# A change to a kernel

A Trainium2 kernel in raw Bass. Each change is traced through the code before it is run; then its result is given, and at the end why.

## The inputs

From the reference program:

~~~python
kernel_name = 'mk_gnn_preln_d2_gnn_r32_376f50'
~~~

The reference program's inputs, by name, type and shape:

~~~text
x: float32 [50000, 128]
src: int32 [25000]
dst: int32 [25000]
edge_attr_64: float32 [25000, 64]
L0_gnn_W_embed: float32 [128, 128]
L0_gnn_a_src: float32 [4, 32]
L0_gnn_a_dst: float32 [4, 32]
L0_gnn_W_lin: float32 [128, 128]
L0_gnn_bias: float32 [128]
L1_gnn_W1: float32 [320, 128]
L1_gnn_b1: float32 [128]
L1_gnn_W2: float32 [128, 128]
L1_gnn_b2: float32 [128]
L1_gnn_Wa: float32 [64, 1]
L1_gnn_ba: float32 [1]
~~~

## The kernel

This version passes the check below. Parts that the changes do not touch are left out, as marked.

~~~python
from contextlib import ExitStack
import concourse.bass as bass
from concourse import mybir
F32 = mybir.dt.float32
BF16 = mybir.dt.bfloat16
I32 = mybir.dt.int32
ALU = mybir.AluOpType
ACT = mybir.ActivationFunctionType
AX_X = mybir.AxisListType.X
P = 128
D = 128
HEADS = 4
HD = D // HEADS
COLS_PER_IT = 4
ROWS = 8
NODES_PER_IT = P * ROWS
SLOPE = 0.2
EPS = 1e-5
BIG = 3.0e38
def gnn_program(nc, x, src, dst, bond, w_embed, a_src, a_dst, w_lin, bias0, w1, b1, w2, b2, wa, ba, out):
    N = x.shape[0]
    E = src.shape[0]
    BOND = bond.shape[1]
    COLS = -(-E // P)
    COLS += -COLS % COLS_PER_IT
    ITS = COLS // COLS_PER_IT
    FULL = E // COLS
    TAIL = E - FULL * COLS
    LAST = FULL
    assert FULL == P - 1 and 0 < TAIL < COLS and ITS % 2 == 1
# ... lines 31 to 36 left out
    x1 = nc.dram_tensor("x1_rows", (N, D), F32, kind="Internal").ap()
    ranked = nc.dram_tensor("ranked_edges", (P * COLS, 2), I32, kind="Internal").ap()
    spill = nc.dram_tensor("base_rows", (P, COLS * D), F32, kind="Internal").ap()
    ctx = ExitStack()
    with ctx:
        def sb(name, shape, dt=F32):
            return ctx.enter_context(nc.sbuf_tensor(name, shape, dt))
        def sem(name):
            return ctx.enter_context(nc.semaphore(name))
        ps = [ctx.enter_context(nc.psum_tensor(f"bank{i}", [P, 512], F32)) for i in range(8)]
        G4 = COLS_PER_IT
        H = sb("H", [P, COLS * D])
        BD = sb("BD", [P, COLS * BOND])
        XE = sb("XE", [P, 2, COLS_PER_IT, 2, D])
        XN = sb("XN", [P, 2, ROWS, D])
        R = sb("R", [P, 16, D])
        TS = sb("TS", [P, 2, 512])
        O = sb("O", [P, 2, ROWS, D])
        BS = sb("BS", [P, 2, COLS_PER_IT, D])
        key0i = BD[:, 0:COLS].bitcast(I32)
        key1i = BD[:, COLS:2 * COLS].bitcast(I32)
        nexti = sb("nexti", [P, 1], I32)
        gidx0 = BD[:, 12000:12000 + 2 * COLS].bitcast(I32).rearrange("p (j s) -> p j s", s=2)
        gidx = sb("gidx", [P, COLS, 2], I32)
        sidx = sb("sidx", [P, COLS], I32)
        hidx = sb("hidx", [P, 1], I32)
        hend = sb("hend", [P, COLS])
        Rw = R[:, :, :].rearrange("p t d -> p (t d)")
        key0 = sb("key0", [P, COLS])
        key1 = sb("key1", [P, COLS])
        nextf = sb("nextf", [P, 1])
        same = sb("same", [P, COLS])
        nsame = sb("nsame", [P, COLS])
        hmask = sb("hmask", [P, COLS])
        bw = sb("bw", [P, COLS])
# ... lines 72 to 77 stand in the diff
        ltri = sb("ltri", [P, 2 * P])
        utri = sb("utri", [P, P])
        ones = R[:, 10, :]
        epsc = sb("epsc", [P, 1])
        spare = sb("spare", [P, G4])
        wes = sb("wes", [P, D + HEADS])
        wls = sb("wls", [P, D + HEADS])
        w1s = sb("w1s", [P, 3, D])
        w2s = sb("w2s", [P, D])
        abr = R[:, 8:10, :]
        wabr = sb("wabr", [P, BOND])
        babr = sb("babr", [P, 1])
        b1c = sb("b1c", [P, 1])
        brow = TS[0:1, 0, 0:2 * D].rearrange("p (n d) -> p n d", n=2)
        b3 = sb("b3", [3, 2, 512], BF16)
        b3r = TS[0:1, 1, 256:512].bitcast(BF16)
        bt = TS[0:1, 1, 0:2 * D].rearrange("p (n d) -> p n d", n=2)
# ... lines 95 to 103 left out
        CH = 8
        NCH = P // CH
        count = BD[:, 512:512 + (2 * NCH + 1) * COLS].rearrange("p (n j) -> p n j", j=COLS)
        hit = BD[:, 8192:8192 + CH * COLS]
        lane = BD[:, 10240:10240 + COLS]
        left = BD[:, 10496:10496 + COLS]
        rank = BD[:, 10752:10752 + COLS].bitcast(I32)
        pairs = BD[:, 11008:11008 + 2 * COLS].bitcast(I32).rearrange("p (j s) -> p j s", s=2)
        rank1 = sb("rank1", [P, 1], I32)
        pair1 = sb("pair1", [P, 2], I32)
        unsorted = sb("unsorted", [P, 1], I32)
        down = sb("down", [P, 1])
        def col(j):
            return bass.ds(j * D, D)
        ld_idx, ld_w, ld_bd = sem("ld_idx"), sem("ld_w"), sem("ld_bd")
        pads_set, tri_init, consts, zeroed, wchain = (sem(n) for n in (
            "pads_set", "tri_init", "consts", "zeroed", "wchain"))
        (checked, summed, order_known, ld_all, ranks_ready, rank_copied, rank_go, ranked_out, ld_ranked, lanes_set, counted) = (
            sem(n) for n in ("checked", "summed", "order_known", "ld_all", "ranks_ready", "rank_copied", "rank_go", "ranked_out",
                             "ld_ranked", "lanes_set", "counted"))
        dummy_rows, b_parts, ld_b3 = sem("dummy_rows"), sem("b_parts"), sem("ld_b3")
        with nc.Block() as block:
            @block.sync
            def _(sp):
                sp.wait_ge(pads_set, 3)
                for t, a in ((key0i, dst), (key1i, src)):
                    sp.dma_start(t[0:FULL, :], a[0:FULL * COLS].rearrange("(p j) -> p j", j=COLS)).then_inc(ld_idx, 16)
                    sp.dma_start(t[LAST:P, 0:TAIL], a[FULL * COLS:E].rearrange("(p j) -> p j", p=1)).then_inc(ld_idx, 16)
                with nc.allow_non_contiguous_dma(reason="one key per partition"):
                    sp.dma_start(nexti[0:FULL - 1, :],
                                 dst[COLS:FULL * COLS].rearrange("(p j) -> p j", j=COLS)[:, 0:1]).then_inc(ld_idx, 16)
                    sp.dma_start(nexti[FULL - 1:FULL, :],
                                 dst[FULL * COLS:FULL * COLS + 1].rearrange("(p j) -> p j", p=1)).then_inc(ld_idx, 16)
                sp.wait_ge(order_known, 1)
                with sp.If(sp.value_load(unsorted[0:1, 0:1]) > 0):
                    sp.dma_start(H[:, 0:E].bitcast(I32), dst.rearrange("(o e) -> o e", o=1).to_broadcast([P, E])).then_inc(ld_all, 16)
# ... lines 140 to 146 left out
                part = [b3r[:, 0:2 * D], b3r[:, 2 * D:4 * D], TS[0:1, 0, 256:384].bitcast(BF16)]
                for n in range(3):
                    for layer in range(2):
                        c = 3 + layer
                        sp.dma_start(b3[n:n + 1, layer, 0:c * D].rearrange("p (c d) -> p c d", d=D),
                                     part[n][:, layer * D:(layer + 1) * D].unsqueeze(1).to_broadcast([1, c, D])).then_inc(ld_b3, 16)
                sp.wait_ge(zeroed, 1)
                for n in range(3):
                    sp.dma_start(out[N + n * P:N + (n + 1) * P, :], O[:, 0, 0, :]).then_inc(dummy_rows, 16)
            @block.scalar
            def _(act):
                act.dma_start(wes[:, 0:D], w_embed).then_inc(ld_w, 16)
                act.dma_start(wls[:, 0:D], w_lin).then_inc(ld_w, 16)
                act.dma_start(abr[:, 0, :], a_src.rearrange("(o h) d -> o (h d)", o=1).to_broadcast([P, D])).then_inc(ld_w, 16)
                act.dma_start(abr[:, 1, :], a_dst.rearrange("(o h) d -> o (h d)", o=1).to_broadcast([P, D])).then_inc(ld_w, 16)
                act.dma_start(w1s[:, 0, :], w1[0:D, :]).then_inc(ld_w, 16)
                act.dma_start(w1s[:, 1, :], w1[D:2 * D, :]).then_inc(ld_w, 16)
                act.dma_start(w1s[0:BOND, 2, :], w1[2 * D:2 * D + BOND, :]).then_inc(ld_w, 16)
                act.dma_start(w2s[:, :], w2).then_inc(ld_w, 16)
                act.dma_start(wabr[:, :], wa.rearrange("c o -> o c").to_broadcast([P, BOND])).then_inc(ld_w, 16)
                act.dma_start(babr[:, :], ba.rearrange("(o c) -> o c", o=1).to_broadcast([P, 1])).then_inc(ld_w, 16)
# ... lines 168 to 172 left out
            def _(pool):
                nc.gpsimd.memset(ones, 1.0).then_inc(tri_init, 1)
                pool.wait_ge(tri_init, 1)
                for t, pattern, mult, op in ((ident, [[-1, P]], 1, ALU.is_equal), (ltri[:, P:2 * P], [[-1, P]], 1, ALU.is_gt),
                                             (utri, [[1, P]], -1, ALU.is_gt)):
                    nc.gpsimd.affine_select(out=t[:, 0:P], in_=ones, compare_op=op, fill=0.0, base=0,
                                            pattern=pattern, channel_multiplier=mult).then_inc(consts, 1)
# ... lines 180 to 185 left out
                with pool.If(pool.value_load(unsorted[0:1, 0:1]) > 0):
                    lim = pool.to_reg(P * COLS - 1)
                    pool.wait_ge(ranks_ready, 1)
                    with pool.Fori(0, COLS) as j:
                        nc.gpsimd.tensor_copy(rank1[:, :], rank[:, bass.ds(j, 1)]).then_inc(rank_copied, 1)
                        nc.gpsimd.tensor_copy(pair1[:, :], pairs[:, bass.ds(j, 1), :].rearrange("p o s -> p (o s)")).then_inc(rank_copied, 1)
                        pool.wait_ge(rank_copied, 2 * j + 2)
                        pool.sem_inc(rank_go, 1)
                        pool.indirect_dma_start(ranked, bass.IndirectOffsetOnAxis(rank1[:, 0:1], 0), pair1[:, :], None,
                                                bounds_check=lim, oob_is_err=True).then_inc(ranked_out, 16)
# ... lines 196 to 198 left out
            def _(pe):
                pe.wait_ge(consts, 4)
                pe.wait_ge(checked, 1)
                nc.tensor.matmul(ps[0][:, 0:1], ltri[:, 0:P], down[:, :], start=True, stop=True).then_inc(summed, 1)
            @block.vector
            def _(dve):
                links = [0]
                def link(ins):
                    links[0] += 1
                    ins.then_inc(wchain, 1)
                    dve.wait_ge(wchain, links[0])
# ... lines 210 to 224 left out
                nc.vector.tensor_reduce(down[:, :], Rw[:, 0:COLS], AX_X, ALU.max).then_inc(checked, 1)
# ... lines 226 to 229 left out
                nc.vector.tensor_copy(unsorted[:, :], ps[0][:, 0:1]).then_inc(order_known, 1)
                dve.wait_ge(order_known, 1)
                with dve.If(dve.value_load(unsorted[0:1, 0:1]) > 0):
                    chained = [0]
                    def chain(ins):
# ... lines 235 to 284 left out
                link(nc.vector.tensor_scalar(he, he, -far, far, ALU.mult, ALU.add))
                link(nc.vector.tensor_scalar(nextf[:, :], nextf[:, :], -far, far, ALU.mult, ALU.add))
                nc.vector.tensor_tensor(hidx[:, :], nextf[:, :], key0[:, 0:1], ALU.add)
                link(nc.vector.tensor_tensor(sidx[:, :], he, key0[:, :], ALU.add))
                dve.wait_ge(ld_w, 16 * 13)
                for k, res in ((0, wes[:, D:D + HEADS]), (1, wls[:, D:D + HEADS])):
                    link(nc.vector.tensor_tensor(R[:, k, :], wes[:, 0:D], abr[:, k, :], ALU.mult))
                    link(nc.vector.tensor_reduce(res, R[:, k, :].rearrange("p (h d) -> p h d", h=HEADS), AX_X, ALU.add))
                part = [b3r[:, n * 2 * D:(n + 1) * 2 * D].rearrange("p (n d) -> p n d", n=2) for n in range(2)]
                part.append(TS[0:1, 0, 256:384].bitcast(BF16).rearrange("p (n d) -> p n d", n=2))
# ... lines 295 to 303 left out
        def moments(link, par, n, done):
            link(nc.vector.tensor_tensor(sm[:, 0:n], st[:, 0:n, 1], st[:, 0:n, 4], ALU.subtract))
            nc.vector.tensor_tensor(sa[:, par, 0:n], st[:, 0:n, 1], st[:, 0:n, 4], ALU.add)
            nc.vector.tensor_tensor(sc[:, 0:n], st[:, 0:n, 2], st[:, 0:n, 5], ALU.add)
            link(nc.vector.tensor_tensor(sm[:, 0:n], sm[:, 0:n], sm[:, 0:n], ALU.mult))
            nc.vector.scalar_tensor_tensor(var[:, par, 0:n], sm[:, 0:n], D / 4.0, sc[:, 0:n], ALU.mult, ALU.add).then_inc(done, 1)
        def scales(link, par, n, done):
            link(nc.vector.reciprocal(rstd[:, par, 0:n], std[:, par, 0:n]))
            nc.vector.scalar_tensor_tensor(nmr[:, par, 0:n], sa[:, par, 0:n], -0.5, rstd[:, par, 0:n],
                                           ALU.mult, ALU.mult).then_inc(done, 1)
# ... lines 314 to 324 left out
        XE3 = BD[:, 0:3072].rearrange("p (u c s d) -> p u c s d", u=3, c=G4, s=2)
        XN3 = BD[:, 3072:6144].rearrange("p (u r d) -> p u r d", u=3, r=ROWS)
        O3 = BD[:, 6144:9216].rearrange("p (u r d) -> p u r d", u=3, r=ROWS)
        BS3 = BD[:, 9216:10752].rearrange("p (u c d) -> p u c d", u=3, c=G4)
        ld_xe = [[sem(f"l0_gathered{u}{c}") for c in range(G4)] for u in range(3)]
        ld_xn = [sem(f"l0_nodes{u}") for u in range(3)]
        st_o = [sem(f"l0_stored{u}") for u in range(3)]
        st_b = [sem(f"l0_spilled{u}") for u in range(3)]
        var_ready, std_ready, norm_ready, re_ready, rn_ready = (sem(n) for n in (
            "l0_var", "l0_std", "l0_norm", "l0_edge_rows", "l0_node_rows"))
        t_ready, ts_ready, mm_done, h_taken, out_taken, h_go = (sem(n) for n in (
            "l0_transposed", "l0_ts", "l0_products", "l0_h_taken", "l0_out_taken", "l0_h_go"))
        vchain, ix_ready, go = sem("l0_vchain"), sem("l0_ix"), sem("l0_go")
        psT, psA, psB = ps[0:2], ps[2:4], ps[4:6]
# ... lines 339 to 351 left out
        with nc.Block() as block:
            @block.gpsimd
            def _(pool):
                lim = pool.to_reg(N - 1)
                def gather(it, u, k, released):
                    nc.gpsimd.tensor_copy(ix3[:, u, :, :], gidx0[:, bass.ds(it * G4, G4), :]).then_inc(ix_ready, 1)
                    for c in range(G4):
# ... lines 359 to 362 left out
                        pool.sem_inc(go, 1)
                        for s in range(2):
                            pool.indirect_dma_start(XE3[:, u, c, s, :], None, x, bass.IndirectOffsetOnAxis(ix3[:, u, c, s:s + 1], 0),
                                                    bounds_check=lim, oob_is_err=False).then_inc(ld_xe[u][c], 16)
# ... lines 367 to 374 left out
            def _(sp):
                def load(it, u):
                    sp.dma_start(XN3[:, u, :, :], x[bass.ds(node0(it), NODES_PER_IT), :].rearrange("(p r) c -> p r c", r=ROWS)
                                 ).then_inc(ld_xn[u], 16)
                def body(it, u, k):
                    sp.wait_ge(out_taken, G4 * (it + 1))
                    if isinstance(it, int) and it == ITS - 1:
                        sp.wait_ge(st_o[(u + 2) % 3], 16 * (ITS // 3))
                    sp.dma_start(x1[bass.ds(node0(it), NODES_PER_IT), :].rearrange("(p r) c -> p r c", r=ROWS),
                                 O3[:, u, :, :]).then_inc(st_o[u], 16)
                    sp.dma_start(spill[:, bass.ds(it * G4 * D, G4 * D)],
                                 BS3[:, u, :, :].rearrange("p c d -> p (c d)")).then_inc(st_b[u], 16)
                    if upto(it, ITS - 4):
                        load(it + 3, u)
# ... lines 389 to 398 stand in the diff
                    n = [0]
                    def link(ins):
                        n[0] += 1
                        ins.then_inc(vchain, 1)
                        dve.wait_ge(vchain, base + n[0])
                    return link
                def measure(it, u, k, chunk, link):
# ... lines 406 to 415 left out
                def scale_edges(it, u, g):
                    if step_past(it, g, 4):
                        dve.wait_ge(t_ready, G4 * it + g - 3)
                    for s in range(g % 2, 2):
                        t = 4 * g + s
                        last = nc.vector.tensor_scalar(R[:, t, :], XE3[:, u, g, s, :], rstd[:, u, t:t + 1], nmr[:, u, t:t + 1],
                                                       ALU.mult, ALU.add)
                    last.then_inc(re_ready, 1)
                def take(it, u, k, g):
                    j = it * G4 + g
                    if g == 0 and past(k):
                        dve.wait_ge(st_o[u], 16 * k)
                        dve.wait_ge(st_b[u], 16 * k)
                    dve.wait_ge(mm_done, G4 * it + g + 1)
                    b = psB[g % 2]
                    nc.vector.tensor_tensor(BS3[:, u, g, :], b[:, 2 * D:3 * D], XE3[:, u, g, 1, :], ALU.add)
                    nc.vector.tensor_copy(Z[:, bass.ds(j, 1), :], b[:, 3 * D:3 * D + HEADS].rearrange("p (o h) -> p o h", o=1))
                    nc.vector.tensor_tensor(O3[:, u, 2 * g:2 * g + 2, :], b[:, 0:2 * D].rearrange("p (r c) -> p r c", r=2),
                                            XN3[:, u, 2 * g:2 * g + 2, :], ALU.add).then_inc(out_taken, 1)
# ... lines 435 to 468 left out
            def _(act):
                def take_h(it, g):
                    act.wait_ge(mm_done, G4 * it + g + 1)
                    act.sem_inc(h_go, 1)
                    nc.scalar.copy(H[:, col(it * G4 + g)], psA[g % 2][:, 0:D]).then_inc(h_taken, 1)
# ... lines 474 to 485 left out
                def body(it, u, k):
                    for g in range(G4):
# ... lines 488 to 490 left out
                        nc.scalar.activation(TS[:, g % 2, :], psT[g % 2][:, :], ACT.Relu).then_inc(ts_ready, 1)
# ... lines 492 to 513 left out
            def _(pe):
# ... lines 515 to 522 left out
                def product(it, g):
                    a, b, t = psA[g % 2], psB[g % 2], TS[:, g % 2, :]
# ... lines 525 to 527 left out
                    nc.tensor.matmul(b[:, 0:3 * D + HEADS], on3[:, :], b3[:, 0, 0:3 * D + HEADS], start=True, stop=False, skip_group_check=True)
                    pe.wait_ge(ts_ready, G4 * it + g + 1)
                    nc.tensor.matmul(a[:, 0:D], t[:, 0:D], wes[:, 0:D], start=True, stop=True, skip_group_check=True)
                    nc.tensor.matmul(b[:, 3 * D:3 * D + HEADS], t[:, 0:D], wes[:, D:D + HEADS], start=False, stop=False, skip_group_check=True)
                    nc.tensor.matmul(b[:, 2 * D:3 * D + HEADS], t[:, D:2 * D], wls[:, :], start=False, stop=False, skip_group_check=True)
# ... lines 533 to 535 left out
                    last.then_inc(mm_done, 1)
                def body(it, u, k):
                    for g in range(G4):
                        if g < G4 - 1:
                            flip(it, g + 1)
                        elif upto(it, ITS - 2):
                            flip(it + 1, 0)
                        product(it, g)
# ... lines 544 to 551 stand in the diff
        Nf = XN[:, :, :, :].rearrange("p u r d -> p (u r d)")
        CH = COLS * HEADS
        F = Rf[:, 0:CH].rearrange("p (j h) -> p j h", h=HEADS)
        Q = Rf[:, CH:2 * CH].rearrange("p (j h) -> p j h", h=HEADS)
        M = Of[:, 0:CH].rearrange("p (j h) -> p j h", h=HEADS)
        pen = Of[:, CH:CH + COLS]
# ... lines 558 to 569 stand in the diff
        carry_mask = Nf[:, 1408:1536]
        headrow = Nf[:, 1536:1664]
        tick = Nf[:, 1664:1665]
        bwork = TS[:, :, 0:G4 * BOND].rearrange("p u (c b) -> p u c b", b=BOND)
        zb = Nf[:, 1700:1700 + COLS]
        s_v, s_ready, s_pe, s_exp = (sem(n) for n in ("sm_chain", "sm_ends", "sm_rows", "sm_exp"))
        bd_pads = sem("bd_pads")
# ... lines 577 to 594 stand in the diff
                        last = nc.tensor.transpose(ps[3 * (r % 2) + q // 4][:, (q % 4) * P:(q % 4 + 1) * P],
                                                   c.to_broadcast([P, P]), ident[:, :])
                    last.then_inc(s_pe, 1)
            @block.scalar
            def _(act):
                act.wait_ge(s_exp, 1)
                nc.scalar.activation(Z[:, :, :], Z[:, :, :], ACT.Exp).then_inc(s_exp, 1)
            @block.vector
            def _(dve):
                links = [0]
                def link(ins):
# ... lines 606 to 663 stand in the diff
                link(nc.vector.scalar_tensor_tensor(carry_mask, keyr[:, 0:P], key0[:, COLS - 1:COLS], utri[:, :], ALU.is_equal, ALU.mult))
        ld_b = [sem("sc_base0"), sem("sc_base1")]
        sc_done = [sem("sc_done0"), sem("sc_done1")]
        (sc_rows, sc_run, sc_heads, sc_carry, sc_head_row, sc_chain, sc_bond, sc_ix, sc_go, sc_sig) = (sem("sc_" + n) for n in (
            "rows", "run", "heads", "carry", "head_row", "chain", "bond", "ix", "go", "sigmoid"))
        with nc.Block() as block:
            @block.sync
            def _(sp):
                def body(it, u, k):
                    if past(k):
                        sp.wait_ge(sc_rows, it - 1)
                    sp.dma_start(BS[:, u, :, :].rearrange("p c d -> p (c d)"), spill[:, bass.ds(it * G4 * D, G4 * D)]).then_inc(ld_b[u], 16)
# ... lines 676 to 681 stand in the diff
                    if c == 0:
                        dve.wait_ge(sc_rows, it + 1)
                    else:
                        need(v)
                    return mark(nc.vector.scalar_tensor_tensor(headrow, O[:, u, c, :], hend[:, bass.ds(it * G4 + c, 1)], headrow,
                                                               ALU.mult, ALU.add))
                def body(it, u, k):
                    n = [0]
# ... lines 690 to 695 left out
                    hv = H[:, bass.ds(it * G4 * D, G4 * D)]
                    pv = Z[:, bass.ds(it * G4, G4), :].rearrange("p j h -> p (j h)").unsqueeze(2).to_broadcast([P, G4 * HEADS, HD])
                    h3 = hv.rearrange("p (g d) -> p g d", d=HD)
                    v = mark(nc.vector.tensor_tensor(h3, h3, pv, ALU.mult))
                    w = bwork[:, u, :, :]
                    b = mark(nc.vector.tensor_tensor(w, BD[:, bass.ds(it * G4 * BOND, G4 * BOND)].rearrange("p (j c) -> p j c", c=BOND),
                                                     wabr[:, :].unsqueeze(1).to_broadcast([P, G4, BOND]), ALU.mult))
                    vh = None
                    for c in range(G4):
# ... lines 705 to 707 left out
                        before = col(j if isinstance(it, int) and j == 0 else j - 1)
                        need(v)
                        v = mark(nc.vector.scalar_tensor_tensor(H[:, col(j)], H[:, before], same[:, bass.ds(j, 1)], H[:, col(j)],
                                                                ALU.mult, ALU.add))
                        if c == 1:
                            need(b)
                            nc.vector.tensor_reduce(zb[:, bass.ds(it * G4, G4)], w, AX_X, ALU.add).then_inc(sc_bond, 1)
# ... lines 715 to 722 left out
                    nc.vector.tensor_tensor(O[:, u, 0:G4, :], hv.rearrange("p (c d) -> p c d", d=D), BS[:, u, :, :], ALU.add).then_inc(sc_rows, 1)
# ... lines 724 to 736 left out
                nc.vector.tensor_tensor(O[:, 0, ROWS - 1, :], headrow, ps[6][:, 0:D], ALU.add).then_inc(sc_head_row, 1)
            @block.tensor
            def _(pe):
                pe.wait_ge(sc_run, 1)
                nc.tensor.matmul(ps[6][:, 0:D], carry_mask, H[:, (COLS - 1) * D:COLS * D], start=True, stop=True).then_inc(sc_carry, 1)
# ... lines 742 to 747 left out
            def _(pool):
                lim = pool.to_reg(N - 1)
                def body(it, u, k):
                    if past(k):
                        pool.wait_ge(sc_done[u], 16 * G4 * k)
                    nc.gpsimd.tensor_copy(sx[:, u, :], sidx[:, bass.ds(it * G4, G4)]).then_inc(sc_ix, 1)
# ... lines 754 to 756 left out
                    for c in range(G4):
                        pool.indirect_dma_start(x1, bass.IndirectOffsetOnAxis(sx[:, u, c:c + 1], 0), O[:, u, c, :], None,
                                                bounds_check=lim, oob_is_err=False).then_inc(sc_done[u], 16)
                loop(pool, body)
                pool.wait_ge(sc_head_row, 1)
                pool.indirect_dma_start(x1, bass.IndirectOffsetOnAxis(hidx[:, 0:1], 0), O[:, 0, ROWS - 1, :], None,
                                        bounds_check=lim, oob_is_err=False).then_inc(sc_heads, 16)
                pool.wait_ge(sc_heads, 16)
                for u in range(2):
                    pool.wait_ge(sc_done[u], 16 * G4 * (ITS // 2 + 1 - u))
        XN4 = [XN[:, 0, :, :], XN[:, 1, :, :]] + [XE[:, u, :, :, :].rearrange("p c s d -> p (c s) d") for u in range(2)]
        R4 = [R[:, 0:ROWS, :], R[:, ROWS:2 * ROWS, :], O[:, 0, :, :], O[:, 1, :, :]]
        XD4 = [BS[:, 0, :, :], BS[:, 1, :, :]] + [TS[:, u, :].rearrange("p (c d) -> p c d", d=D) for u in range(2)]
        ld_n = [sem(f"dn_nodes{u}") for u in range(4)]
        ld_d = [sem(f"dn_gathered{u}") for u in range(4)]
        st_n = [sem(f"dn_stored{u}") for u in range(4)]
# ... lines 773 to 778 stand in the diff
            for it in range(4):
                body(it, it, 0)
            with eng.Fori(1, ITS // 4 - 1) as i:
                for u in range(4):
                    body(4 * i + u, u, i)
            for it in range(4 * (ITS // 4 - 1), ITS):
                body(it, it % 4, it // 4)
        with nc.Block() as block:
            @block.sync
            def _(sp):
                def load(it, u):
                    sp.dma_start(XN4[u], x1[bass.ds(node0(it), NODES_PER_IT), :].rearrange("(p r) c -> p r c", r=ROWS)).then_inc(ld_n[u], 16)
                def body(it, u, k):
                    sp.wait_ge(dn_out, it + 1)
                    if isinstance(it, int) and it == ITS - 1:
                        sp.wait_ge(st_n[(u + 3) % 4], 16 * (ITS // 4))
                    sp.dma_start(out[bass.ds(node0(it), NODES_PER_IT), :].rearrange("(p r) c -> p r c", r=ROWS), R4[u]).then_inc(st_n[u], 16)
# ... lines 796 to 803 left out
            def _(pool):
                lim = pool.to_reg(N - 1)
                def gather(it, u):
                    nc.gpsimd.tensor_copy(ix4[:, u, :], gidx[:, bass.ds(it * G4, G4), 1]).then_inc(dn_ix, 1)
                    pool.wait_ge(dn_ix, it + 1)
                    pool.sem_inc(dn_go, 1)
                    for c in range(G4):
                        pool.indirect_dma_start(XD4[u][:, c, :], None, x1, bass.IndirectOffsetOnAxis(ix4[:, u, c:c + 1], 0),
                                                bounds_check=lim, oob_is_err=False).then_inc(ld_d[u], 16)
                def body(it, u, k):
                    if upto(it, ITS - 5):
                        pool.wait_ge(dn_flip, it + 1)
                        gather(it + 4, u)
# ... lines 817 to 822 stand in the diff
                    n = [0]
                    def link(ins):
                        n[0] += 1
                        ins.then_inc(dn_chain, 1)
                        dve.wait_ge(dn_chain, base + n[0])
                    return link
                def measure(it, u, k, par, link):
                    dve.wait_ge(ld_n[u], 16 * (k + 1))
# ... lines 831 to 837 left out
                def scale_dst(it, u, k, par):
                    for c in range(ACT_DST, G4):
                        t = ROWS + c
                        last = nc.vector.tensor_scalar(XD4[u][:, c, :], XD4[u][:, c, :], rstd[:, par, t:t + 1], nmr[:, par, t:t + 1],
                                                       ALU.mult, ALU.add)
                    last.then_inc(dn_dst_v, 1)
                def finish(it, u):
                    dve.wait_ge(dn_nodes, it + 1)
                    nc.vector.scalar_tensor_tensor(R4[u], R4[u], 0.0, XN4[u], ALU.max, ALU.add).then_inc(dn_out, 1)
# ... lines 847 to 866 left out
            def _(act):
                def keep(it):
                    act.wait_ge(dn_flip, it + 1)
                    act.sem_inc(dn_kgo, 1)
                    nc.scalar.activation(H[:, bass.ds(it * G4 * D, G4 * D)], ps[0][:, :], ACT.Relu).then_inc(dn_kept, 1)
# ... lines 872 to 893 left out
            def _(pe):
                def body(it, u, k):
                    pe.wait_ge(dn_dst_a, it + 1)
                    pe.wait_ge(dn_dst_v, it + 1)
                    if past(k) or u:
                        pe.wait_ge(dn_kept, it)
                    for c in range(G4):
# ... lines 901 to 907 stand in the diff
        UPD = [BS[:, u, :, :].rearrange("p c d -> p (c d)") for u in range(2)] + [TS[:, u, :] for u in range(2)]
# ... lines 909 to 919 stand in the diff
            @block.gpsimd
            def _(pool):
# ... lines 922 to 932 stand in the diff
                    for pair in range(2):
                        if pair == 0:
                            pool.wait_ge(ms_sx, it + 1)
                            pool.wait_ge(ms_upd, it + 1)
                        if past(k) or u or pair:
                            pool.wait_ge(ms_add, 32 * (2 * it + pair))
                        pool.sem_inc(ms_sgo, 1)
                        for c in (2 * pair, 2 * pair + 1):
                            pool.indirect_dma_start(out, bass.IndirectOffsetOnAxis(sx[:, u, c:c + 1], 0),
                                                    UPD[u][:, c * D:(c + 1) * D], None,
                                                    bounds_check=limo, oob_is_err=True, compute_op=ALU.add).then_inc(ms_add, 16)
                        if more:
                            if pair == 0:
                                pool.wait_ge(ms_flip, it + 2)
# ... lines 947 to 958 stand in the diff
            def _(dve):
                LINKS = 7
                def linker(base):
                    n = [0]
                    def link(ins):
                        n[0] += 1
                        ins.then_inc(ms_chain, 1)
                        dve.wait_ge(ms_chain, base + n[0])
                    return link
                def measure(it, u, k, par, link):
                    dve.wait_ge(ld_s[u], 16 * G4 * (k + 1))
                    for c in range(G4):
                        last = stats(XS4[u][:, c, :], c)
# ... lines 972 to 976 left out
                def match(it, u, early, reused, link):
                    dve.wait_ge(ms_keys, it + 1)
                    if not early:
                        dve.wait_ge(ms_sum, it - 1)
                    for c in range(G4):
                        kc = key1[:, bass.ds(it * G4 + c, 1)]
                        p0 = c // 2 * 2 * P
                        nc.vector.tensor_scalar(S2[u % 2][:, c * 2 * P:(c + 1) * 2 * P], bK[u % 2][:, p0:p0 + 2 * P], kc, None, ALU.is_equal)
                        w = (1 + c % 2) * P
                        j0 = c // 2 * 3 * P + c % 2 * P
                        nc.vector.scalar_tensor_tensor(junk[:, j0:j0 + w], bK[u % 2][:, p0:p0 + w], kc, ltri[:, 2 * P - w:2 * P],
                                                       ALU.is_equal, ALU.mult, accum_out=cnt[:, c:c + 1])
                    k4 = key1[:, bass.ds(it * G4, G4)]
                    link(nc.vector.tensor_tensor(kdif, spare[:, :], k4, ALU.subtract))
                    link(nc.vector.tensor_scalar(tt, cnt, 1.0, None, ALU.min))
                    link(nc.vector.tensor_tensor(tt, kdif, tt, ALU.mult))
                    if reused:
                        dve.wait_ge(ms_add, 16 * G4 * (it - 3))
                    nc.vector.tensor_tensor(sx[:, u, :], tt, k4, ALU.add).then_inc(ms_sx, 1)
                def body(it, u, k):
# ... lines 997 to 999 left out
                    for c in range(G4):
                        last = nc.vector.tensor_scalar(MS[:, c * D:(c + 1) * D], bM[:, c * D:(c + 1) * D], bw[:, bass.ds(it * G4 + c, 1)],
                                                       None, ALU.mult)
                    last.then_inc(ms_scaled, 1)
# ... lines 1004 to 1016 left out
            def _(act):
                def columns(it):
                    nc.scalar.copy(bnd, BD[:, bass.ds(it * G4 * BOND, G4 * BOND)])
                    nc.scalar.copy(kcol, key1[:, bass.ds(it * G4, G4)]).then_inc(ms_col, 1)
                def rescale(it, u, par):
                    act.wait_ge(ms_norm, it + 1)
                    for c in range(G4):
                        last = nc.scalar.activation(XS4[u][:, c, :], XS4[u][:, c, :], ACT.Identity, bias=nmr[:, par, c:c + 1],
                                                    scale=rstd[:, par, c:c + 1])
                    last.then_inc(ms_src, 1)
                def take_bond(it):
# ... lines 1028 to 1030 left out
                    nc.scalar.copy(BT[0:BOND, :], bB[0:BOND, :]).then_inc(ms_bt, 1)
                def take_src(it):
                    act.wait_ge(ms_flip, it + 1)
# ... lines 1034 to 1041 left out
                def body(it, u, k):
# ... lines 1043 to 1047 left out
                    act.wait_ge(ms_sum, it + 1)
                    if past(k):
                        act.wait_ge(ms_add, 16 * G4 * (it - 3))
                    nc.scalar.copy(UPD[u], bU[:, :]).then_inc(ms_upd, 1)
# ... lines 1052 to 1071 left out
            def _(pe):
                def keys(it, u):
                    pe.wait_ge(ms_col, it + 1)
                    if past(it):
                        pe.wait_ge(ms_bt, it)
                    if not isinstance(it, int) or it > 1:
                        pe.wait_ge(ms_sx, it - 1)
# ... lines 1079 to 1084 left out
                def flip(it, u):
# ... lines 1086 to 1090 left out
                    last.then_inc(ms_flip, 1)
# ... lines 1092 to 1099 left out
                def messages(it):
                    if past(it):
                        pe.wait_ge(ms_scaled, it)
# ... lines 1103 to 1108 left out
                def body(it, u, k):
                    if upto(it, ITS - 2):
                        hidden(it + 1)
                    pe.wait_ge(ms_scaled, it + 1)
                    if past(k) or u:
                        pe.wait_ge(ms_upd, it)
                    pe.wait_ge(ms_sx, it + 1)
# ... lines 1116 to 1119 left out
                    last.then_inc(ms_sum, 1)
# ... lines 1121 to 1150 left out
~~~

## The check

Each version is built for the chip and then run in the instruction-level simulator with its race detector on. The run must end, and the outputs must be finite and agree with the reference within bounds. A version can fail by a data race, a semaphore race, a deadlock, NaN or inf, wrong values, a read of memory that it has not written, or a refusal by the build. The simulator fills memory that was never written with NaN and refuses most reads of bytes that still belong to an earlier tile. The race detector takes semaphore waits and drains, with what follows from them, as order. Queue order serves between TensorE's matmuls and transposes, except in the row-tile case below; on another engine it does not order a compute instruction's write after an earlier compute instruction's read, whatever the distance. It also counts as data races, when nothing orders them, two engines on one PSUM bank and 32-partition quadrant, reads included; two matmuls from different row tiles of one tiling mode into one bank and quadrant; and two Pool instructions in which different Q7 cores both read or both write the same 16 partitions, the cores being counted from each operand's start partition. A wait on an engine's compute instruction covers its earlier compute instructions. Most reads of SBUF or PSUM bytes last written under another tensor's name are refused, padding included.

## Change 1, to the kernel above

~~~diff
--- before.py
+++ after.py
@@ -72,6 +72,7 @@
         Z = sb("Z", [P, COLS, HEADS])
         ix = sb("ix", [P, 4, COLS_PER_IT], I32)
         ix3 = sb("ix3", [P, 3, COLS_PER_IT, 2], I32)
+        ixs = sb("ixs", [P, 4, COLS_PER_IT], I32)
         ix4 = ix
         sx = sb("sx", [P, 4, COLS_PER_IT], I32)
         ident = sb("ident", [P, P])
@@ -389,10 +390,6 @@
                 for n in range(3):
                     load(n, n)
                 loop3(sp, body)
-                sp.wait_ge(dummy_rows, 48)
-                for u in range(3):
-                    sp.wait_ge(st_o[u], 16 * (ITS // 3 + (u == 0)))
-                    sp.wait_ge(st_b[u], 16 * (ITS // 3 + (u == 0)))
             @block.vector
             def _(dve):
                 def linker(base):
@@ -544,8 +541,6 @@
                 flip(0, 0)
                 pe.wait_ge(ld_b3, 16 * 6)
                 loop3(pe, body)
-        def view(t, n, m):
-            return t.rearrange("p (a b) -> p a b", b=m) if n else t
         Rf = R[:, :, :].rearrange("p t d -> p (t d)")
         Of = O[:, :, :, :].rearrange("p u r d -> p (u r d)")
         Xf = XE[:, :, :, :, :].rearrange("p u c s d -> p (u c s d)")
@@ -558,12 +553,12 @@
         penn = Of[:, CH + COLS:CH + 2 * COLS]
         tmask = Of[:, CH + 2 * COLS:CH + 3 * COLS]
         free_ = Of[:, CH + 3 * COLS:CH + 4 * COLS]
-        rows = Xf[:, 0:10 * 256].rearrange("p (a q) -> p a q", q=256) if False else None
-        keyr = Xf[:, 0:256]
-        valr = Xf[:, 256:256 + HEADS * 256].rearrange("p (h q) -> p h q", q=256)
-        m_h = Xf[:, 1280:1536]
-        m_t = Xf[:, 1536:1792]
-        work = Nf[:, 0:HEADS * 256].rearrange("p (h q) -> p h q", q=256)
+        keyr = BS[:, :, :, :].rearrange("p u c d -> p (u c d)")[:, 0:256]
+        m_h = TS[:, 0, 0:256]
+        m_t = TS[:, 0, 256:512]
+        p_h = TS[:, 1, 0:256]
+        p_t = TS[:, 1, 256:512]
+        work = Xf.rearrange("p (s h q) -> p s h q", s=2, q=256)
         pm = Nf[:, 1024:1280]
         ends = Nf[:, 1280:1296]
         tot = Nf[:, 1296:1304].rearrange("p (s h) -> p s h", h=HEADS)
@@ -577,18 +572,26 @@
         with nc.Block() as block:
             @block.sync
             def _(sp):
+                sp.wait_ge(dummy_rows, 48)
+                for u in range(3):
+                    sp.wait_ge(st_o[u], 16 * (ITS // 3 + (u == 0)))
+                    sp.wait_ge(st_b[u], 16 * (ITS // 3 + (u == 0)))
+                sp.dma_start(BD[0:48, :], bond[0:48 * COLS, :].rearrange("(p j) c -> p (j c)", j=COLS)).then_inc(ld_bd, 16)
+                sp.dma_start(BD[48:96, :], bond[48 * COLS:96 * COLS, :].rearrange("(p j) c -> p (j c)", j=COLS)).then_inc(ld_bd, 16)
                 sp.wait_ge(bd_pads, 1)
-                sp.dma_start(BD[0:112, :], bond[0:112 * COLS, :].rearrange("(p j) c -> p (j c)", j=COLS)).then_inc(ld_bd, 16)
-                sp.dma_start(BD[112:FULL, :], bond[112 * COLS:FULL * COLS, :].rearrange("(p j) c -> p (j c)", j=COLS)).then_inc(ld_bd, 16)
+                sp.dma_start(BD[96:FULL, :], bond[96 * COLS:FULL * COLS, :].rearrange("(p j) c -> p (j c)", j=COLS)).then_inc(ld_bd, 16)
                 sp.dma_start(BD[LAST:P, 0:TAIL * BOND], bond[FULL * COLS:E, :].rearrange("(p j) c -> p (j c)", p=1)).then_inc(ld_bd, 16)
-                sp.wait_ge(ld_bd, 16 * 3)
             @block.gpsimd
             def _(pool):
-                nc.gpsimd.memset(BD[96:P, :], 0.0).then_inc(bd_pads, 1)
+                for u in range(3):
+                    pool.wait_ge(st_o[u], 16 * (ITS // 3 + (u == 0)))
+                    pool.wait_ge(st_b[u], 16 * (ITS // 3 + (u == 0)))
+                nc.gpsimd.memset(BD[96:P, TAIL * BOND:COLS * BOND], 0.0).then_inc(bd_pads, 1)
             @block.tensor
             def _(pe):
                 for r in range(3):
-                    pe.wait_ge(s_ready, r + 1)
+                    if r > 0:
+                        pe.wait_ge(s_ready, r)
                     n = 2 if r == 0 else 2 * HEADS
                     for q in range(n):
                         c = (key0[:, 0:1], key0[:, COLS - 1:COLS])[q] if r == 0 else ends[:, q:q + 1]
@@ -606,58 +609,62 @@
                     links[0] += 1
                     ins.then_inc(s_v, 1)
                     dve.wait_ge(s_v, links[0])
-                nc.vector.tensor_copy(pen[:, 0:1], key0[:, 0:1]).then_inc(s_ready, 1)
+                nc.vector.scalar_tensor_tensor(Z[:, :, :], Z[:, :, :], SLOPE, Z[:, :, :], ALU.mult, ALU.max)
+                nc.vector.tensor_scalar(penn, nsame[:, :], -1.0, BIG, ALU.add, ALU.mult)
+                nc.vector.tensor_scalar(tmask, key0[:, :], key0[:, COLS - 1:COLS], None, ALU.is_equal)
+                link(nc.vector.tensor_scalar(pen, same[:, :], -1.0, BIG, ALU.add, ALU.mult))
+                link(nc.vector.tensor_tensor(free_, hmask[:, :], tmask, ALU.max))
+                link(nc.vector.scalar_tensor_tensor(tmask, hmask[:, :], -1.0, tmask, ALU.mult, ALU.add))
+                nc.vector.tensor_scalar(free_, free_, -1.0, 1.0, ALU.mult, ALU.add)
+                nc.vector.tensor_scalar(tmask, tmask, 0.0, None, ALU.max)
                 for h in range(HEADS):
-                    link(nc.vector.tensor_scalar(F[:, :, h], Z[:, :, h], SLOPE, None, ALU.mult))
-                link(nc.vector.tensor_tensor(Z[:, :, :], Z[:, :, :], F[:, :, :], ALU.max))
-                link(nc.vector.tensor_scalar(pen, same[:, :], -1.0, BIG, ALU.add, ALU.mult))
-                nc.vector.tensor_scalar(penn, nsame[:, :], -1.0, BIG, ALU.add, ALU.mult)
-                link(nc.vector.tensor_scalar(tmask, key0[:, :], key0[:, COLS - 1:COLS], None, ALU.is_equal))
-                link(nc.vector.tensor_tensor(free_, hmask[:, :], tmask, ALU.max))
-                link(nc.vector.tensor_scalar(free_, free_, -1.0, 1.0, ALU.mult, ALU.add))
-                link(nc.vector.scalar_tensor_tensor(tmask, hmask[:, :], -1.0, tmask, ALU.mult, ALU.add))
-                link(nc.vector.tensor_scalar(tmask, tmask, 0.0, None, ALU.max))
+                    last = nc.vector.tensor_tensor_scan(F[:, :, h], pen, Z[:, :, h], -BIG, ALU.add, ALU.max)
+                link(last)
                 for h in range(HEADS):
-                    link(nc.vector.tensor_tensor_scan(F[:, :, h], pen, Z[:, :, h], -BIG, ALU.add, ALU.max))
-                for h in range(HEADS):
-                    link(nc.vector.tensor_tensor_scan(Q[:, ::-1, h], penn[:, ::-1], F[:, ::-1, h], 0.0, ALU.add, ALU.max))
-                link(nc.vector.tensor_copy(ends[:, 0:HEADS], Q[:, 0, :]))
+                    last = nc.vector.tensor_tensor_scan(Q[:, ::-1, h], penn[:, ::-1], F[:, ::-1, h], 0.0, ALU.add, ALU.max)
+                link(last)
+                nc.vector.tensor_copy(ends[:, 0:HEADS], Q[:, 0, :])
+                nc.vector.tensor_copy(ends[:, HEADS:2 * HEADS], Q[:, COLS - 1, :]).then_inc(s_ready, 1)
                 dve.wait_ge(s_pe, 1)
                 link(nc.vector.tensor_copy(keyr, ps[0][:, 0:256]))
-                link(nc.vector.tensor_scalar(m_h, keyr, key0[:, 0:1], None, ALU.is_equal))
+                nc.vector.tensor_scalar(m_h, keyr, key0[:, 0:1], None, ALU.is_equal)
                 link(nc.vector.tensor_scalar(m_t, keyr, key0[:, COLS - 1:COLS], None, ALU.is_equal))
-                nc.vector.tensor_copy(ends[:, HEADS:2 * HEADS], Q[:, COLS - 1, :]).then_inc(s_ready, 1)
-                def combine(bank0, r, is_max):
+                nc.vector.tensor_scalar(p_h, m_h, -1.0, BIG, ALU.add, ALU.mult)
+                link(nc.vector.tensor_scalar(p_t, m_t, -1.0, BIG, ALU.add, ALU.mult))
+                def combine(bank0, r, masks, op, op2):
                     dve.wait_ge(s_pe, r)
-                    for half in range(2):
-                        link(nc.vector.tensor_copy(valr[:, :, half * P:(half + 1) * P],
-                                                   ps[bank0 + half][:, :].rearrange("p (h q) -> p h q", q=P)))
-                    for s, m in ((0, m_h), (1, m_t)):
+                    for s, m in enumerate(masks):
+                        for half in range(2):
+                            last = nc.vector.tensor_tensor(work[:, s, :, half * P:(half + 1) * P],
+                                                           ps[bank0 + half][:, :].rearrange("p (h q) -> p h q", q=P),
+                                                           m[:, half * P:(half + 1) * P].unsqueeze(1).to_broadcast([P, HEADS, P]), op)
+                    link(last)
+                    for s in range(2):
+                        last = nc.vector.tensor_reduce(tot[:, s, :], work[:, s, :, :], AX_X, op2)
+                    for h in range(HEADS):
+                        last = nc.vector.tensor_tensor(M[:, :, h], Q[:, :, h], free_, ALU.mult)
+                    link(last)
+                    for s, m in ((0, hmask[:, :]), (1, tmask)):
                         for h in range(HEADS):
-                            link(nc.vector.tensor_tensor(work[:, h, :], valr[:, h, :], m, ALU.mult))
-                        if is_max:
-                            link(nc.vector.tensor_scalar(pm, m, -1.0, BIG, ALU.add, ALU.mult))
-                            for h in range(HEADS):
-                                link(nc.vector.tensor_tensor(work[:, h, :], work[:, h, :], pm, ALU.add))
-                        link(nc.vector.tensor_reduce(tot[:, s, :], work[:, :, :], AX_X, ALU.max if is_max else ALU.add))
-                    for h in range(HEADS):
-                        link(nc.vector.tensor_tensor(M[:, :, h], Q[:, :, h], free_, ALU.mult))
-                        link(nc.vector.scalar_tensor_tensor(M[:, :, h], hmask[:, :], tot[:, 0, h:h + 1], M[:, :, h], ALU.mult, ALU.add))
-                        link(nc.vector.scalar_tensor_tensor(M[:, :, h], tmask, tot[:, 1, h:h + 1], M[:, :, h], ALU.mult, ALU.add))
-                combine(3, 2, True)
+                            last = nc.vector.scalar_tensor_tensor(M[:, :, h], m, tot[:, s, h:h + 1], M[:, :, h], ALU.mult, ALU.add)
+                        link(last)
+                combine(3, 2, (p_h, p_t), ALU.add, ALU.max)
                 nc.vector.tensor_tensor(Z[:, :, :], Z[:, :, :], M[:, :, :], ALU.subtract).then_inc(s_exp, 1)
+                nc.vector.tensor_scalar(pm[:, 0:1], hmask[:, COLS - 1:COLS], -1.0, 1.0, ALU.mult, ALU.add)
+                link(nc.vector.tensor_scalar(pen, nsame[:, :], -1.0, 1.0, ALU.mult, ALU.add))
                 dve.wait_ge(s_exp, 2)
                 for h in range(HEADS):
-                    link(nc.vector.tensor_tensor_scan(F[:, :, h], same[:, :], Z[:, :, h], 0.0, ALU.mult, ALU.add))
-                link(nc.vector.tensor_scalar(pen, nsame[:, :], -1.0, 1.0, ALU.mult, ALU.add))
+                    last = nc.vector.tensor_tensor_scan(F[:, :, h], same[:, :], Z[:, :, h], 0.0, ALU.mult, ALU.add)
+                link(last)
                 for h in range(HEADS):
-                    link(nc.vector.tensor_tensor(F[:, :, h], F[:, :, h], pen, ALU.mult))
+                    last = nc.vector.tensor_tensor(F[:, :, h], F[:, :, h], pen, ALU.mult)
+                link(last)
                 for h in range(HEADS):
-                    link(nc.vector.tensor_tensor_scan(Q[:, ::-1, h], nsame[:, ::-1], F[:, ::-1, h], 0.0, ALU.mult, ALU.add))
-                link(nc.vector.tensor_copy(ends[:, 0:HEADS], Q[:, 0, :]))
-                link(nc.vector.tensor_scalar(pm[:, 0:1], hmask[:, COLS - 1:COLS], -1.0, 1.0, ALU.mult, ALU.add))
+                    last = nc.vector.tensor_tensor_scan(Q[:, ::-1, h], nsame[:, ::-1], F[:, ::-1, h], 0.0, ALU.mult, ALU.add)
+                link(last)
+                nc.vector.tensor_copy(ends[:, 0:HEADS], Q[:, 0, :])
                 nc.vector.tensor_scalar(ends[:, HEADS:2 * HEADS], Q[:, COLS - 1, :], pm[:, 0:1], None, ALU.mult).then_inc(s_ready, 1)
-                combine(0, 3, False)
+                combine(0, 3, (m_h, m_t), ALU.mult, ALU.add)
                 link(nc.vector.reciprocal(M[:, :, :], M[:, :, :]))
                 link(nc.vector.tensor_tensor(Z[:, :, :], Z[:, :, :], M[:, :, :], ALU.mult))
                 nc.vector.memset(headrow, 0.0)
@@ -676,6 +683,7 @@
                 loop(sp, body)
             @block.vector
             def _(dve):
+                dve.wait_ge(ld_bd, 16 * 4)
                 STEPS = 6 + G4
                 HEAD_SKIPPED = G4
                 def head(it, u, c, v, mark, need):
@@ -773,6 +781,9 @@
         (dn_var, dn_std, dn_norm, dn_nodes, dn_dst_a, dn_dst_v, dn_flip, dn_kept, dn_out, dn_chain, dn_ix, dn_go, dn_kgo) = (
             sem("dn_" + n) for n in ("var", "std", "norm", "rows", "dst_act", "dst_dve", "flipped", "kept", "out", "chain",
                                      "ix", "go", "kept_go"))
+        XS4 = [XE[:, u, 2 * v:2 * v + 2, :, :].rearrange("p c s d -> p (c s) d") for u in range(2) for v in range(2)]
+        ld_s = [sem(f"ms_gathered{u}") for u in range(4)]
+        ms_ix = sem("ms_ix")
         NT = ROWS + G4
         ACT_DST = 2
         def loop4(eng, body):
@@ -817,6 +828,14 @@
                 for n in range(4):
                     gather(n, n)
                 loop4(pool, body)
+                for n in range(4):
+                    nc.gpsimd.tensor_copy(ixs[:, n, :], gidx[:, n * G4:(n + 1) * G4, 0]).then_inc(ms_ix, 1)
+                    pool.wait_ge(ms_ix, n + 1)
+                    if n % 2 == 0:
+                        pool.wait_ge(dn_out, ITS - 2 + n // 2)
+                    for c in range(G4):
+                        pool.indirect_dma_start(XS4[n][:, c, :], None, x1, bass.IndirectOffsetOnAxis(ixs[:, n, c:c + 1], 0),
+                                                bounds_check=lim, oob_is_err=False).then_inc(ld_s[n], 16)
             @block.vector
             def _(dve):
                 def linker(base):
@@ -901,7 +920,6 @@
                         last = nc.tensor.transpose(ps[0][:, c * D:(c + 1) * D], XD4[u][:, c, :], ident[:, :])
                     last.then_inc(dn_flip, 1)
                 loop4(pe, body)
-        XS4 = [XE[:, u, 2 * v:2 * v + 2, :, :].rearrange("p c s d -> p (c s) d") for u in range(2) for v in range(2)]
         Nf4 = XN[:, :, :, :].rearrange("p u r d -> p (u r d)")
         HS, BT, HID, MS = (Nf4[:, n * 512:(n + 1) * 512] for n in range(4))
         S2 = [O[:, u, :, :].rearrange("p r d -> p (r d)") for u in range(2)]
@@ -909,11 +927,10 @@
         junk = Rw[:, 0:768]
         cnt, tt, kcol, kdif = (Rw[:, 768 + 4 * n:772 + 4 * n] for n in range(4))
         bnd = Rw[:, 1024:1024 + G4 * BOND]
-        ld_s = [sem(f"ms_gathered{u}") for u in range(4)]
         (ms_var, ms_std, ms_norm, ms_src, ms_keys, ms_bond, ms_flip, ms_hs, ms_bt, ms_s, ms_cnt, ms_hid, ms_hidr, ms_msg,
-         ms_scaled, ms_sum, ms_upd, ms_ix, ms_go, ms_sgo, ms_sx, ms_chain, ms_col) = (sem("ms_" + n) for n in (
+         ms_scaled, ms_sum, ms_upd, ms_go, ms_sgo, ms_sx, ms_chain, ms_col) = (sem("ms_" + n) for n in (
             "var", "std", "norm", "src", "keys", "bond", "flip", "hs", "bt", "s", "cnt", "hid", "hidr", "msg",
-            "scaled", "sum", "upd", "ix", "go", "sgo", "sx", "chain", "col"))
+            "scaled", "sum", "upd", "go", "sgo", "sx", "chain", "col"))
         ms_add = sem("ms_add")
         bK, (bB, bS, bH, bM, bU) = ps[0:2], ps[2:7]
         with nc.Block() as block:
@@ -922,11 +939,11 @@
                 lim = pool.to_reg(N - 1)
                 limo = pool.to_reg(N + 3 * P - 1)
                 def fetch_ix(it, u):
-                    nc.gpsimd.tensor_copy(ix4[:, u, :], gidx[:, bass.ds(it * G4, G4), 0]).then_inc(ms_ix, 1)
+                    nc.gpsimd.tensor_copy(ixs[:, u, :], gidx[:, bass.ds(it * G4, G4), 0]).then_inc(ms_ix, 1)
                     pool.wait_ge(ms_ix, it + 1)
                     pool.sem_inc(ms_go, 1)
                 def fetch(u, c):
-                    pool.indirect_dma_start(XS4[u][:, c, :], None, x1, bass.IndirectOffsetOnAxis(ix4[:, u, c:c + 1], 0),
+                    pool.indirect_dma_start(XS4[u][:, c, :], None, x1, bass.IndirectOffsetOnAxis(ixs[:, u, c:c + 1], 0),
                                             bounds_check=lim, oob_is_err=False).then_inc(ld_s[u], 16)
                 def body(it, u, k):
                     more = upto(it, ITS - 6)
@@ -947,12 +964,10 @@
                                 fetch_ix(it + 5, (u + 1) % 4)
                             fetch((u + 1) % 4, 2 * pair)
                             fetch((u + 1) % 4, 2 * pair + 1)
-                for n in range(5):
-                    if n == 4:
-                        pool.wait_ge(ms_flip, 1)
-                    fetch_ix(n, n % 4)
-                    for c in range(G4):
-                        fetch(n % 4, c)
+                pool.wait_ge(ms_flip, 1)
+                fetch_ix(4, 0)
+                for c in range(G4):
+                    fetch(0, c)
                 loop4(pool, body)
                 pool.wait_ge(ms_add, 16 * COLS)
             @block.vector
~~~

### Trace

1. Hunks in order.
 - `ixs` [P,4,4] I32 is added, 64 bytes per partition.
 - At the end of layer 0, sync loses its waits on `dummy_rows`, `st_o`, `st_b`.
 - `view`, `rows`, `valr` go. `keyr` moves to BS. The masks `m_h`, `m_t`, `p_h`, `p_t` live in TS. `work` covers all of XE.
 - The softmax block takes the moved waits on sync, splits the BD load into four DMAs, narrows the pad memset, and drops the `ld_bd` wait.
 - PE round 0 no longer waits. The DVE softmax code is rewritten with fewer links.
 - The scatter block's DVE waits for `ld_bd` at 64.
 - `XS4`, `ld_s`, `ms_ix` are declared earlier, and the node block's Pool prefetches four source tiles. The message block fetches only tile 4 up front.

2. Sizes. Slot arithmetic: `ITS // 3 + (u == 0)` implies ITS mod 3 = 1, and `st_n[(u + 3) % 4]` with count `ITS // 4` fits ITS mod 4 = 1. ITS = 49 and COLS = 196 fit, and `gidx0` ending at 12392 fits BOND = 64. The full space total cannot be formed because declarations are left out; growth is 64 bytes.

3. BD load. Which accesses of BD could still be live? XE3, XN3, O3 and BS3 are BD slices. Layer 0 compute ended before the block boundary; the stores from O3 and BS3 are covered by the `st_o`/`st_b` waits on both sync and Pool. Rows 0..95 are disjoint from the memset of rows 96..127. Rows 96..126 and the start of row 127 load after `bd_pads`. Row 127 from `TAIL * BOND` on stays zero, so every byte is written. `ld_bd` receives four increments of 16, and DVE waits for 64 before its first BD read. The message block's ACT read follows another block boundary. Closed.

4. x1 and spill. Pool itself waits for all `st_o` before the scatter block; sync waits for `st_b` before reading spill there. Both DRAM orders remain.

5. PE rounds. Round 0 transposes two key0 columns into ps[0] and raises `s_pe` to 1. Round 1 waits `s_ready` 1, raised by the second `ends` copy, which covers the first; it writes banks 3 and 4. Round 2 waits `s_ready` 2 and writes banks 0 and 1. DVE's read of ps[0] for `keyr` is linked before it can raise `s_ready` to 2. DVE rewrites `ends` only after `s_pe` 2. No bank is shared at one time.

6. DVE opening. Z in place, `penn`, `tmask`, then linked `pen`: the link covers the first three. `free_` reads tmask and links; tmask is rewritten and links; then both receive in-place finals. The four F scans read pen and Z, and their last link covers the finals. The Q scans read F and penn after that link. `max(0.2*z, z)` matches the old two-step form.

7. `combine`. Work has 2*4*256 = 2048 elements, exactly XE. Each half is [P,4,128], with one PSUM input and an SBUF mask, legal for DVE. Adding `(m-1)*BIG` leaves matching values exact and drives others to about -3e38, finite; each row matches itself. tot and M share a link; the hmask pass links, then the tmask pass links. For the second call, work, tot and M were last read before the `link(... pen ...)`, which covers them. F is multiplied by pen after its scans' link; Q is overwritten after its old readers linked. `pm[:,0:1]` is covered before use. Closed.

8. Views. BS and TS are untouched by layer 0's in-flight DMAs, since O3 and BS3 are BD slices. keyr is read for `carry_mask` before the block boundary, and BS is reloaded after it. Names remain BS, TS and XE.

9. The remaining moved wait is `dummy_rows`. Its DMAs are `sp.dma_start(out[N + n * P:...], O[:, 0, 0, :])`: they read O elements 0..127 of each partition. What writes those next? `M = Of[:, 0:CH]`, with CH = COLS*4 = 784, written by DVE in `combine` through `M[:, :, h]`. Before the change sync waited for 48 before the layer 0 block ended, so the boundary passed that order to DVE. Now `sp.wait_ge(dummy_rows, 48)` stands in the same block as those writes. DVE waits there only on `s_v`, `s_pe` and `s_exp`; none is raised by sync, nor by PE or ACT after something from sync. Pool's new waits name only `st_o` and `st_b`.

10. Does something else order the read? DVE in layer 0 waits on later sync loads such as `ld_xn`. The Trainium skill's DMA page says that a later descriptor's completion on one queue implies earlier ones finished reading, yet also that completion is not FIFO per issuing engine and that the completion semaphore is the ordering an author has. The check counts semaphore waits and drains; no printed wait on `dummy_rows` reaches DVE. Lines 435 to 468 are left out and could hold one. The block boundary orders engines, but nothing printed makes it wait for DMAs.

11. Prefetch. XS4[0], XS4[1] lie in XE[:,0], which is XN4[2]; its last user is it = 46, and `dn_out` >= 47 covers that finish. XS4[2], XS4[3] lie in XN4[3], last user 47, covered by `dn_out` >= 48. `ms_ix` goes 1..4, then tile 4 waits for 5. Tile 4 overwrites `ixs[:, 0]` and slot 0 after `ms_flip` 1, which follows DVE's `ld_s[0]` wait at 64. x1 is only read. `ms_go` loses four increments, and no printed line waits on it. Nothing on DVE depends on these gathers before the next block, so no cycle arises.

12. Weighing. Arithmetic, banks, BD pads and prefetch close. The one open point is the DMA read of `O[:, 0, 0, :]` against DVE's first M write: its wait moved past the boundary that carried it to DVE. The data would almost surely come out right in time, but the order rests on no printed semaphore. The forecast is a data race on O; the doubt is whether a left-out wait or queue order credits it.

Verdict before the run: it fails with a data race (chance of passing: 42 in 100).

### Result

The version passed the check.

## Why change 1 passed

A near version failed with a data race:

~~~text
RaceCondition: Single-core race (core 0)
WRITE(BD) without proper synchronization with prior op READ(BD) that updates l0_stored0 to 272, but this WRITE only waited on l0_stored0 >= 256. The prior op is SDMA packets on HWDGE queue of SP (qSPDynamicHW) engines 0,1,2,3,4,5,6,7,8,9,10,11,12,13,14,15 (#160 on engine 0).
Prior Instruction I-1058 :  SP DMACopy wait:S[l0_stored2]>=256 out=[dt.float32@x1_rows_set+6268928:[[1024, 128], [1, 1024]]] in=[dt.float32@BD_set+6144:[[12544, 128], [1, 1024]]] queue=qSPDynamicHW mode=Copy oob_is_err=True cce_op=AluOpType.bypass single_packet=False ant_dge_precooked=True  update:S[l0_stored0]+=16
[cut]
~~~

From that version to this one:

~~~diff
--- before.py
+++ after.py
@@ -573,4 +573,8 @@
             @block.sync
             def _(sp):
+                sp.wait_ge(dummy_rows, 48)
+                for u in range(3):
+                    sp.wait_ge(st_o[u], 16 * (ITS // 3 + (u == 0)))
+                    sp.wait_ge(st_b[u], 16 * (ITS // 3 + (u == 0)))
                 sp.dma_start(BD[0:48, :], bond[0:48 * COLS, :].rearrange("(p j) c -> p (j c)", j=COLS)).then_inc(ld_bd, 16)
                 sp.dma_start(BD[48:96, :], bond[48 * COLS:96 * COLS, :].rearrange("(p j) c -> p (j c)", j=COLS)).then_inc(ld_bd, 16)
@@ -578,10 +582,9 @@
                 sp.dma_start(BD[96:FULL, :], bond[96 * COLS:FULL * COLS, :].rearrange("(p j) c -> p (j c)", j=COLS)).then_inc(ld_bd, 16)
                 sp.dma_start(BD[LAST:P, 0:TAIL * BOND], bond[FULL * COLS:E, :].rearrange("(p j) c -> p (j c)", p=1)).then_inc(ld_bd, 16)
-                sp.wait_ge(dummy_rows, 48)
-                for u in range(3):
-                    sp.wait_ge(st_o[u], 16 * (ITS // 3 + (u == 0)))
-                    sp.wait_ge(st_b[u], 16 * (ITS // 3 + (u == 0)))
             @block.gpsimd
             def _(pool):
+                for u in range(3):
+                    pool.wait_ge(st_o[u], 16 * (ITS // 3 + (u == 0)))
+                    pool.wait_ge(st_b[u], 16 * (ITS // 3 + (u == 0)))
                 nc.gpsimd.memset(BD[96:P, TAIL * BOND:COLS * BOND], 0.0).then_inc(bd_pads, 1)
             @block.tensor
~~~

Layer 0 ends with sync stores still reading BD slices such as `O3 = BD[:, 6144:9216]`. The change moves their waits into the block that overwrites BD.

BD has two writers there. Sync loads bond rows only after `st_o` and `st_b` reach `16 * (ITS // 3 + (u == 0))`. Pool repeats those waits before its memset. Sync's load of rows 96 and up also waits for `bd_pads`.

The near version had sync's waits after the loads and none on Pool. Its message shows the last slot-0 store reading at offset 6144, the start of O3. That store takes `l0_stored0` to 272 = 16 * 17, while the write had waited only for 256. The part of the message shown names no writing instruction: a sync load or the memset is likely.

`dummy_rows` is a second risk, because DVE writes M over O without waiting on it. Layer 0's `dve.wait_ge(st_o[u], 16 * k)` likely covers it. Those stores follow the dummy DMAs on SP's queue, both have 128 partitions and use all 16 engines, and the DMA page says a later completion guarantees earlier reads are finished. The last store in the message has no such later completion that the writer waited for.

That the write in the message needed the reader's full count, with no later completion to stand in for it, comes from the message and the DMA page.

On a chip. No chip run of this version is shown, and a pass in the simulator leaves that open.

The trace in hindsight. Step 10 went wrong. It recalled that a later completion means earlier descriptors "finished reading", then set it aside with "completion is not FIFO per issuing engine". That warning concerns DMAs on fewer engines and data that must have landed. Here the hazard is DVE writing O after a DMA read it, and both DMAs spread over 16 engines.

The step assumed that only a wait on `dummy_rows` could count. It looked at `ld_xn` but never followed `dve.wait_ge(st_o[u], 16 * k)` in `take`. That wait is printed, as are sync's issue order and both shapes. With k = 16, DVE has seen `l0_stored0` at 256 before M is written, long after the dummy DMAs were issued. The check's wording, "with what follows from them", also allows such an inference.

Step 3 did close the real BD risk with the right lines. Step 2's ITS = 49 agrees with the message's 272 and with its row of 12544 = 196 * 64.

To carry over. When DMA completion waits move past a block boundary, check that each engine overwriting the source waits for the full count. For an older read on the same queue and the same engines, also check whether a wait already made on a later DMA proves that read finished.
